# A change to a kernel

A Trainium2 kernel in raw Bass. Each change is traced through the code before it is run; then its result is given, and at the end why.

## The inputs

The reference program's inputs, by name, type and shape:

~~~text
x: float32 [1250, 512]
src: int32 [20000]
dst: int32 [20000]
L0_gnn_W_self: float32 [512, 512]
L0_gnn_W_neigh: float32 [512, 512]
L0_gnn_b: float32 [512]
L0_mix_w_qkv: float32 [512, 1536]
L0_mix_w_proj: float32 [512, 512]
L0_mix_b_proj: float32 [512]
L0_ffn_w_gate: float32 [1408, 512]
L0_ffn_w_up: float32 [1408, 512]
L0_ffn_w_down: float32 [512, 1408]
~~~

## The kernel

This version passes the check below. Parts that the changes do not touch are left out, as marked.

~~~python
from contextlib import ExitStack
import concourse.bass as bass
from concourse import mybir
F32 = mybir.dt.float32
F32R = mybir.dt.float32r
F16 = mybir.dt.float16
I32 = mybir.dt.int32
ALU = mybir.AluOpType
ACT = mybir.ActivationFunctionType
AX_X = mybir.AxisListType.X
P = 128
N = 1250
D = 512
KC = D // P
NT = (N + P - 1) // P
ROWS = [min(P, N - i * P) for i in range(NT)]
CHUNKS = [(0, 512), (512, 1024), (1024, N)]
CH = len(CHUNKS)
TILES_PER_CHUNK = 512 // P
HEAD = 64
EDGES = 20000
COLS = 2
UK = 125
UNIT = COLS * UK
RING = 4
UNITS = EDGES // UNIT
SRC_W = NT * P
FFN = 1408
FT = FFN // P
UNITS_W = 3 * FT
LN_EPS = 1e-5
Q_EPS = 1e-5
Z_EPS = 1e-6
NORM_EPS = 1e-12
SLOPE = 0.01
BIG = 999.0
PASSES = [(0, 0), (0, 1), (1, 0)]
def gnn_mix_ffn_kernel(nc, x, src, dst, W_self, W_neigh, b, w_qkv, w_proj, b_proj, w_gate, w_up, w_down, out):
    ctx = ExitStack()
    with ctx:
        arena = 16512
        def at(name, shape, dt, offset):
            return nc.alloc_sbuf_tensor_at(name, shape, dt, offset=arena + offset)
        def sem(name):
            return ctx.enter_context(nc.semaphore(name))
        x_sb = at("x_sb", [P, NT, D], F32, 0)
        XT = 20480
        xnT = [at("xnT_h", [P, KC, N], F32R, XT), at("xnT_l", [P, KC, N], F32R, XT + 20000)]
        wdT = [[None] * FT, [None] * FT]
        WB = 60544
        raw_w = at("raw_w", [P, 2, KC, D], F32, WB)
        WS = WB + 16384
# ... lines 53 to 55 left out
        pn = [at("pn_h", [P, NT, D], F32R, R1), at("pn_l", [P, NT, D], F32R, R1 + 20480)]
# ... lines 57 to 61 left out
        zero16 = at("zero16", [P, 512], F16, WS + 6656)
        dst_hot = at("dst_hot", [P, RING * COLS, P], F16, WS + 7680)
        cnt_sb = at("cnt_sb", [P, SRC_W], F32, WS + 9728)
        cnt = [at("cnt_h", [P, NT, P], F32R, WS + 16384), at("cnt_l", [P, NT, P], F32R, WS + 21504)]
        hT = [at("hT_h", [P, FT, N], F32R, WB), at("hT_l", [P, FT, N], F32R, WB + 55008)]
        WT = WB + 2 * 55008
        C0 = R2 + 20480
        guT = [[at(f"guT_{'hl'[q]}{s}", [P, KC, P], F32R, WT + 4096 * s + 2048 * q) for q in (0, 1)] for s in range(4)]
        first_at = [[WB + 10240, WB + 12288], [WB + 14336, C0 + 6144]]
        guT0 = [[at(f"guT0_{'hl'[q]}{s}", [P, KC, P], F32R, first_at[s][q]) for q in (0, 1)] for s in (0, 1)]
        for j in range(FT):
            base = XT + 4096 * j if j < 9 else WT + 4096 * (j - 9)
            for q in (0, 1):
                wdT[q][j] = at(f"wdT_{'hl'[q]}{j}", [P, D], F32R, base + 2048 * q)
        ex = at("ex", [P, 2, D], F32, C0)
        vx = at("vx", [P, 2, KC, P + 2], F32, C0 + 4096)
        kvb = at("kvb", [P, KC, P + 2], F32, C0 + 4096)
        xn = at("xn", [P, 2, D], F32, C0 + 8256)
        kf = at("kf", [P, 2, D], F32, C0 + 12352)
# ... lines 81 to 84 left out
        q_f = at("q_f", [P, 2, KC, P], F32, C1)
        edge = at("edge", [P, 2, COLS, UNITS], F32, C1 + 4096)
        ident = at("ident", [P, P], F32, C1 + 5376)
# ... lines 88 to 92 left out
        col = at("col", [P, 16], F32, small + 256)
        scal = at("scal", [P, 2, 3, KC], F32, small + 320)
        rdeg = at("rdeg", [P, NT], F32, small + 416)
# ... lines 96 to 110 left out
        ps = ctx.enter_context(nc.psum_tensor("ps", [P, 8, 512], F32))
# ... lines 112 to 139 left out
        mix_done, mix_added = sem("mix_done"), sem("mix_added")
        p_done, ph_ready, p_ready = sem("p_done"), sem("ph_ready"), sem("p_ready")
        s_done, s_ready = sem("s_done"), sem("s_ready")
# ... lines 143 to 146 left out
        a_copied, deg_ready = sem("a_copied"), sem("deg_ready")
        at_done, ah_ready, a_ready = sem("at_done"), sem("ah_ready"), sem("a_ready")
        msg_done, g_read, h_ready, ss_ready, nrm_ready = (sem("msg_done"), sem("g_read"), sem("h_ready"),
                                                         sem("ss_ready"), sem("nrm_ready"))
        st2_ready, sd2_ready, xn2_ready = sem("st2_ready"), sem("sd2_ready"), sem("xn2_ready")
        t2_done, t2h_ready, xn2T_ready = sem("t2_done"), sem("t2h_ready"), sem("xn2T_ready")
        f_in = [sem(f"f_in{s}") for s in range(3)]
        qa_ready, q_ready = sem("qa_ready"), sem("q_ready")
        ft_done, fh_ready, fw_ready = sem("ft_done"), sem("fh_ready"), sem("fw_ready")
        gu_done, silu_ready, hid_ready, hh_ready, hl_ready = (sem("gu_done"), sem("silu_ready"), sem("hid_ready"),
                                                             sem("hh_ready"), sem("hl_ready"))
        ffn1_done = sem("ffn1_done")
        down_done, y_final = sem("down_done"), sem("y_final")
        out_done = sem("out_done")
        dve_step, act_step, pool_step = sem("dve_step"), sem("act_step"), sem("pool_step")
        X_LOADS = [(0, 2), (2, 6), (6, NT - 1), (NT - 1, NT)]
        STAT_GROUPS = [(0, 2), (2, 6), (6, NT)]
        K_, V_, Q_, PROJ_, NEIGH_, SELF_ = range(6)
        W_BLOCKS = [w_qkv[:, D:2 * D], w_qkv[:, 2 * D:3 * D], w_qkv[:, 0:D], w_proj, W_neigh, W_self]
        def w_of(block, q):
            return w_hl[block % 3][q]
        T_BANK, K_BANK, V_BANK, ACC_BANK = 0, 2, 4, 6
        ATT_BANK = 4
        A_BANK, MSG_BANK, AT_BANK = 5, 2, 3
        PE_GU = 2
        def cols(i):
            return slice(i * P, i * P + ROWS[i])
        def counts_ps(width):
            return ps[:, A_BANK:A_BANK + 3, :].rearrange("p b n -> p (b n)")[:, 0:width]
        DEG = N
        AT_GROUPS = [(0, 4), (4, 8), (8, NT)]
        def head_rows(i, width):
            bank = ATT_BANK + 2 * (i % 2)
            return ps[0:ROWS[i], bank:bank + 2, :].rearrange("p b (h n) -> p (b h) n", h=2)[:, :, 0:width]
        def ffn_weight(u):
            if u < 2 * FT:
                w = (w_gate, w_up)[u % 2]
                return w[(u // 2) * P:(u // 2 + 1) * P, :].rearrange("p (k n) -> p k n", k=KC)
            j = u - 2 * FT
            return w_down.rearrange("(c p) f -> p c f", p=P)[:, :, j * P:(j + 1) * P]
        def gu_T(u, q):
            return guT0[u][q] if u < 2 else guT[u % 4][q]
        def ffn_weight_T(u, q):
            if u < 2 * FT:
                return gu_T(u, q)[:, :, :]
            return wdT[q][u - 2 * FT][:, :].rearrange("p (c n) -> p c n", c=KC)
        ATT_LAG, YT_LAG = 5, 7
        MIX_LAG = CH * KC
        def unit_of(i, offset):
            return nc.s_assert_within(i + offset, 0, UNITS - 1, skip_runtime_bounds_check_because=
                                      "a window's first unit is at least 0 and its last at most the last unit")
        def ring_slot(i):
            return nc.s_assert_within((i & (RING - 1)) * COLS, 0, (RING - 1) * COLS, skip_runtime_bounds_check_because=
                                      "the lowest bits of a step count number the ring's units")
        DOWN_A = 6
        LEAD = 2
        block = ctx.enter_context(nc.Block())
        @block.sync
        def _(sp):
            def load_x(g):
                i0, i1 = X_LOADS[g]
                if i1 < NT:
                    sp.dma_start(x_sb[:, i0:i1, :], x[i0 * P:i1 * P, :].rearrange("(i p) n -> p i n", p=P)
                                 ).then_inc(x_in[g], 16)
                else:
                    sp.dma_start(x_sb[0:ROWS[-1], i0, :], x[i0 * P:N, :]).then_inc(x_in[g], 16)
            def load_w(blk):
                sp.dma_start(raw_w[:, blk % 2], W_BLOCKS[blk].rearrange("(k p) n -> p k n", p=P)
                             ).then_inc(raw_in[blk % 2], 16)
            load_x(0)
            load_w(K_)
            load_w(V_)
            for g in range(1, len(X_LOADS)):
                load_x(g)
            sp.dma_start(bp_bc[:, :], b_proj.partition_broadcast(P)).then_inc(bias_in, 16)
            sp.dma_start(b_bc[:, :], b.partition_broadcast(P)).then_inc(bias_in, 16)
            sp.dma_start(edge_i[:, 0, :], src.rearrange("(m e) -> m e", e=UNIT)).then_inc(edge_in, 16)
            sp.dma_start(edge_i[:, 1, :], dst.rearrange("(m e) -> m e", e=UNIT)).then_inc(edge_in, 16)
            for blk in range(2, 6):
                if blk == 2:
                    sp.wait_ge(wk_ready, 1)
                else:
                    sp.wait_ge(w_ready, blk - 2)
                load_w(blk)
            sp.wait_ge(s_done, NT)
            for u in range(UNITS_W):
                if u >= 3:
                    sp.wait_ge(q_ready, u - 2)
                sp.dma_start(raw_f[:, u % 3], ffn_weight(u)).then_inc(f_in[u % 3], 16)
            for i in range(NT):
                sp.wait_ge(y_final, i + 1)
                sp.dma_start(out[i * P:i * P + ROWS[i], :], x_sb[0:ROWS[i], i, :]).then_inc(out_done, 16)
            sp.wait_ge(out_done, 16 * NT)
        @block.gpsimd
        def _(pool):
            steps = [0]
            def step(ins):
                steps[0] += 1
                ins.then_inc(pool_step, 1)
                pool.wait_ge(pool_step, steps[0])
            step(pool.iota(ident[:, :], pattern=[[1, P]], base=0, channel_multiplier=-1,
                           allow_small_or_imprecise_dtypes=True))
            pool.tensor_scalar(ident[:, :], ident[:, :], 0.0, None, ALU.is_equal).then_inc(consts, 1)
            pool.memset(vx[:, :, :, P:P + 2], 1.0).then_inc(consts, 1)
            step(pool.iota(prefix[:, :], pattern=[[1, NT + 1]], base=0, channel_multiplier=-1,
                           allow_small_or_imprecise_dtypes=True))
            pool.tensor_scalar(prefix[:, :], prefix[:, :], 0.0, None, ALU.is_gt).then_inc(consts, 1)
            pool.iota(thr[:, :], pattern=[[0, 1]], base=0, channel_multiplier=P,
                      allow_small_or_imprecise_dtypes=True).then_inc(consts, 1)
            pool.iota(unit_m[:, 0, :], pattern=[[1, UNITS]], base=-int(BIG), channel_multiplier=0,
                      allow_small_or_imprecise_dtypes=True).then_inc(consts, 1)
            pool.iota(unit_m[:, 1, :], pattern=[[1, UNITS]], base=1, channel_multiplier=0,
                      allow_small_or_imprecise_dtypes=True).then_inc(consts, 1)
            def w_low(blk):
                pool.wait_ge(wh_ready, blk + 1)
                pool.tensor_tensor(w_of(blk, 1)[:, :, :], raw_w[:, blk % 2], w_of(blk, 0)[:, :, :].bitcast(F32),
                                   ALU.subtract).then_inc(w_ready, 1)
            w_low(V_)
            w_low(Q_)
            pool.wait_ge(bias_in, 32)
            for i in range(NT):
                pool.wait_ge(xn_ready, i + 1)
                pool.tensor_tensor(x_sb[0:ROWS[i], i, :], x_sb[0:ROWS[i], i, :], bp_bc[0:ROWS[i], :],
                                   ALU.add).then_inc(xb_ready, 1)
            pool.wait_ge(acc_done, NT)
            pool.memset(kvb[:, :, :], 0.0).then_inc(kv_zero, 1)
            w_low(PROJ_)
            w_low(NEIGH_)
            w_low(SELF_)
            pool.wait_ge(w_used, 4)
            pool.iota(iota[:, :], pattern=[[1, SRC_W]], base=0, channel_multiplier=0,
                      allow_small_or_imprecise_dtypes=True).then_inc(gnn_const, 1)
            pool.memset(zero16[:, :], 0.0).then_inc(gnn_const, 1)
            pool.wait_ge(w_ready, SELF_)
            pool.memset(src_hot[:, :, N:SRC_W], 1.0).then_inc(gnn_const, 1)
            def quant_diff(u):
                pool.wait_ge(qa_ready, u + 1)
                if u >= 2:
                    pool.wait_ge(ft_done, u - 1)
                pool.tensor_tensor(q_f[:, u % 2], q_f[:, u % 2], raw_f[:, u % 3], ALU.subtract).then_inc(q_ready, 1)
            for u in range(LEAD):
                quant_diff(u)
            for j in range(FT):
                for c, (c0, c1) in enumerate(CHUNKS):
                    if c < 2:
                        quant_diff(2 * j + c + LEAD)
                    g = j * CH + c
                    pool.wait_ge(hh_ready, g + 1)
                    pool.tensor_tensor(hT[1][:, j, c0:c1], act_f[g % 3][:, 0:c1 - c0],
                                       hT[0][:, j, c0:c1].bitcast(F32), ALU.subtract).then_inc(hl_ready, 1)
            for u in range(2 * FT + LEAD, UNITS_W):
                quant_diff(u)
        @block.scalar
        def _(act):
            def w_high(blk):
                act.wait_ge(raw_in[blk % 2], 16 * (blk // 2 + 1))
                if blk >= 3:
                    act.wait_ge(w_used, blk - 2)
                act.activation(w_of(blk, 0)[:, :, :], raw_w[:, blk % 2], ACT.Copy).then_inc(wh_ready, 1)
            def std(g):
                i0, i1 = STAT_GROUPS[g]
                act.wait_ge(stat_done, g + 1)
                act.activation(rstd[:, i0:i1], mv[:, i0:i1, 1], ACT.Sqrt, bias=eps_c[:, 0:1]).then_inc(std_done, 1)
            def high_T(i, done, dest, ready):
                act.wait_ge(done, i + 1)
                act.activation(dest[0][:, :, cols(i)], ps[:, T_BANK + i % 2, :].rearrange(
                    "p (k n) -> p k n", k=KC)[:, :, 0:ROWS[i]], ACT.Copy).then_inc(ready, 1)
# ... lines 314 to 358 left out
            for i in range(NT):
                r = ROWS[i]
                act.wait_ge(p_done, i + 1)
                act.activation(pn[0][0:r, i, :], ps[0:r, V_BANK + i % 2, :], ACT.Copy).then_inc(ph_ready, 1)
            def counts_copy(d):
                act.wait_ge(a_done, d + 1)
                if d >= 1:
                    act.wait_ge(at_done, 3 * d)
                    act.wait_ge(deg_ready, d)
                act.activation(cnt_sb[:, 0:DEG + 1], counts_ps(DEG + 1), ACT.Copy).then_inc(a_copied, 1)
            def counts_high(d):
                for n, (b0, b1) in enumerate(AT_GROUPS):
                    act.wait_ge(at_done, 3 * d + n + 1)
                    act.activation(cnt[0][:, b0:b1, :], ps[:, AT_BANK + (3 * d + n) % 2, 0:(b1 - b0) * P].rearrange(
                        "p (k n) -> p k n", k=b1 - b0), ACT.Copy).then_inc(ah_ready, 1)
            def norm_parts(d):
                r = ROWS[d]
                act.wait_ge(h_ready, d + 1)
                act.activation(ps[0:r, MSG_BANK, :], kf[0:r, d % 2], ACT.Square, accum_out=col[0:r, d % 2:d % 2 + 1]
                               ).then_inc(act_step, 1)
                act.wait_ge(act_step, d + 1)
                act.activation(col[0:r, 2 + d % 2:3 + d % 2], col[0:r, d % 2:d % 2 + 1], ACT.Sqrt).then_inc(ss_ready, 1)
                act.wait_ge(st2_ready, d + 1)
                act.activation(col[0:r, 4 + d % 2:5 + d % 2], mv2[0:r, d % 2, 1:2], ACT.Sqrt, bias=eps_c[0:r, 0:1]
                               ).then_inc(sd2_ready, 1)
            for s in range(NT + 1):
                if s < NT:
                    counts_copy(s)
                if s >= 3:
                    high_T(s - 3, t2_done, xnT, t2h_ready)
                if s >= 2:
                    norm_parts(s - 2)
                if s < NT:
                    counts_high(s)
            def weight_high(u):
                act.wait_ge(ft_done, u + 1)
                if u < 2 * FT and u >= 6:
                    act.wait_ge(gu_done, 2 * CH * ((u - 4) // 2) + 2 * CH)
                if u == 2 * FT:
                    act.wait_ge(ffn1_done, 1)
                act.activation(ffn_weight_T(u, 0), ps[:, T_BANK + u % 2, :].rearrange("p (k n) -> p k n", k=KC),
                               ACT.Copy).then_inc(fh_ready, 1)
            high_T(NT - 2, t2_done, xnT, t2h_ready)
            for u in range(LEAD):
                weight_high(u)
            norm_parts(NT - 1)
            for j in range(FT):
                for c, (c0, c1) in enumerate(CHUNKS):
                    if j == 0 and c == 2:
                        high_T(NT - 1, t2_done, xnT, t2h_ready)
                    g = j * CH + c
                    w = c1 - c0
                    act.wait_ge(gu_done, 2 * g + 1)
                    if g >= 3:
                        act.wait_ge(hl_ready, g - 2)
                    act.activation(act_f[g % 3][:, 0:w], ps[:, PE_GU + c, 0:w], ACT.Silu).then_inc(silu_ready, 1)
                    act.wait_ge(hid_ready, g + 1)
                    act.activation(hT[0][:, j, c0:c1], act_f[g % 3][:, 0:w], ACT.Copy).then_inc(hh_ready, 1)
                    if c < 2 and 2 * j + c + LEAD < 2 * FT:
                        weight_high(2 * j + c + LEAD)
            for u in range(2 * FT, UNITS_W):
                weight_high(u)
        @block.vector
        def _(dve):
            steps = [0]
            def step(ins):
                steps[0] += 1
                ins.then_inc(dve_step, 1)
                dve.wait_ge(dve_step, steps[0])
# ... lines 428 to 438 left out
            def one_over_std(g):
                i0, i1 = STAT_GROUPS[g]
                dve.wait_ge(std_done, g + 1)
                step(dve.reciprocal(rstd[:, i0:i1], rstd[:, i0:i1]))
# ... lines 443 to 456 left out
            def low_T(i, high_done, dest, ready):
                dve.wait_ge(high_done, i + 1)
                dve.tensor_tensor(dest[1][:, :, cols(i)], ps[:, T_BANK + i % 2, :].rearrange(
                    "p (k n) -> p k n", k=KC)[:, :, 0:ROWS[i]], dest[0][:, :, cols(i)].bitcast(F32),
                    ALU.subtract).then_inc(ready, 1)
# ... lines 462 to 560 left out
            def hot_rows(d):
                first = dve.value_load(wreg[0:1, 0, d:d + 1], min_val=0, max_val=UNITS * NT)
                last = dve.value_load(wreg[0:1, 0, d + 1:d + 2], min_val=1, max_val=UNITS * NT)
                offset = dve.value_load(wreg[0:1, 1, d:d + 1], min_val=-UNITS * NT, max_val=UNITS)
                with dve.Fori(first, last) as i:
                    m = unit_of(i, offset)
                    slot = ring_slot(i)
                    dve.wait_ge(hot_free, i + 1)
                    dve.tensor_tensor(dst_hot[0:UK, bass.ds(slot, COLS), :],
                                      iota[0:UK, d * P:(d + 1) * P].unsqueeze(1).to_broadcast([UK, COLS, P]),
                                      edge[0:UK, 1, :, bass.ds(m, 1)].to_broadcast([UK, COLS, P]), ALU.is_equal)
                    for k in range(COLS):
                        last_ = dve.tensor_scalar(src_hot[0:UK, bass.ds(slot + k, 1), 0:N], iota[0:UK, 0:N],
                                                  edge[0:UK, 0, k, bass.ds(m, 1)], None, ALU.is_equal)
                    last_.then_inc(hot_ready, 1)
            def degree(d):
                dve.wait_ge(a_copied, d + 1)
                step(dve.tensor_scalar(col[:, 6:7], cnt_sb[:, DEG:DEG + 1], 1.0, None, ALU.max))
                dve.reciprocal(rdeg[:, d:d + 1], col[:, 6:7]).then_inc(deg_ready, 1)
            def counts_low(d):
                for n, (b0, b1) in enumerate(AT_GROUPS):
                    dve.wait_ge(ah_ready, 3 * d + n + 1)
                    dve.tensor_tensor(cnt[1][:, b0:b1, :], ps[:, AT_BANK + (3 * d + n) % 2, 0:(b1 - b0) * P].rearrange(
                        "p (k n) -> p k n", k=b1 - b0), cnt[0][:, b0:b1, :].bitcast(F32),
                        ALU.subtract).then_inc(a_ready, 1)
            def node_update(d):
                r = ROWS[d]
                s = d % 2
                dve.wait_ge(msg_done, d + 1)
                dve.wait_ge(deg_ready, d + 1)
                step(dve.scalar_tensor_tensor(out=kf[0:r, s], in0=ps[0:r, MSG_BANK, :], scalar=rdeg[0:r, d:d + 1],
                                              in1=self_sb[0:r, d, :], op0=ALU.mult, op1=ALU.add))
                dve.scalar_tensor_tensor(out=kf[0:r, s], in0=kf[0:r, s], scalar=SLOPE, in1=kf[0:r, s],
                                         op0=ALU.mult, op1=ALU.max).then_inc(h_ready, 1)
                dve.wait_ge(h_ready, d + 1)
                dve.wait_ge(ss_ready, d + 1)
                step(dve.tensor_scalar(col[0:r, 8:9], col[0:r, 2 + s:3 + s], NORM_EPS, None, ALU.max))
                step(dve.reciprocal(col[0:r, 9:10], col[0:r, 8:9]))
                step(dve.scalar_tensor_tensor(out=x_sb[0:r, d, :], in0=kf[0:r, s], scalar=col[0:r, 9:10],
                                              in1=x_sb[0:r, d, :], op0=ALU.mult, op1=ALU.add))
                step(dve.bn_stats(stats[0:r, s, :], x_sb[0:r, d, :]))
                dve.bn_aggr(mv2[0:r, s, :], stats[0:r, s, :]).then_inc(st2_ready, 1)
                dve.wait_ge(st2_ready, d + 1)
                dve.wait_ge(sd2_ready, d + 1)
                step(dve.reciprocal(col[0:r, 10:11], col[0:r, 4 + s:5 + s]))
                if d >= 2:
                    dve.wait_ge(t2_done, d - 1)
                dve.tensor_scalar(xn[0:r, s], x_sb[0:r, d, :], mv2[0:r, s, 0:1], col[0:r, 10:11],
                                  ALU.subtract, ALU.mult).then_inc(xn2_ready, 1)
            def quantize(u):
                s = u % 3
                m = u % 2
                dve.wait_ge(f_in[s], 16 * (u // 3 + 1))
                step(dve.tensor_reduce(scal[:, m, 0, :], raw_f[:, s], AX_X, ALU.add, apply_absolute_value=True))
                step(dve.tensor_scalar(scal[:, m, 0, :], scal[:, m, 0, :], 1.0 / P, Q_EPS, ALU.mult, ALU.add))
                dve.tensor_scalar(scal[:, m, 1, :], scal[:, m, 0, :], 0.5, None, ALU.mult)
                step(dve.tensor_scalar(scal[:, m, 2, :], scal[:, m, 0, :], -0.5, None, ALU.mult))
                if u >= 2:
                    dve.wait_ge(ft_done, u - 1)
                for c in range(KC):
                    dve.tensor_scalar(q_f[:, m, c, :], raw_f[:, s, c, :], scal[:, m, 1, c:c + 1],
                                      scal[:, m, 0, c:c + 1], ALU.is_gt, ALU.mult)
                for c in range(KC):
                    last = dve.tensor_scalar(raw_f[:, s, c, :], raw_f[:, s, c, :], scal[:, m, 2, c:c + 1],
                                             scal[:, m, 0, c:c + 1], ALU.is_lt, ALU.mult)
                last.then_inc(qa_ready, 1)
            def weight_low(u):
                dve.wait_ge(fh_ready, u + 1)
                dve.tensor_tensor(ffn_weight_T(u, 1), ps[:, T_BANK + u % 2, :].rearrange("p (k n) -> p k n", k=KC),
                                  ffn_weight_T(u, 0).bitcast(F32), ALU.subtract).then_inc(fw_ready, 1)
            for s in range(NT + 1):
                if s < NT:
                    hot_rows(s)
                if s >= 3:
                    low_T(s - 3, t2h_ready, xnT, xn2T_ready)
                if s >= NT - 1:
                    quantize(s - NT + 1)
                if s >= 2:
                    node_update(s - 2)
                if s < NT:
                    degree(s)
                    counts_low(s)
            low_T(NT - 2, t2h_ready, xnT, xn2T_ready)
            for u in range(LEAD):
                weight_low(u)
            node_update(NT - 1)
            for u in range(LEAD, 2 * LEAD):
                quantize(u)
            for j in range(FT):
                for c, (c0, c1) in enumerate(CHUNKS):
                    if j == 0 and c == 2:
                        low_T(NT - 1, t2h_ready, xnT, xn2T_ready)
                    g = j * CH + c
                    w = c1 - c0
                    dve.wait_ge(gu_done, 2 * g + 2)
                    dve.wait_ge(silu_ready, g + 1)
                    dve.tensor_tensor(act_f[g % 3][:, 0:w], ps[:, PE_GU + CH + c, 0:w], act_f[g % 3][:, 0:w],
                                      ALU.mult).then_inc(hid_ready, 1)
                    u = 2 * j + c + LEAD
                    if c < 2 and u < 2 * FT:
                        weight_low(u)
                        quantize(u + LEAD)
            for u in range(2 * FT, UNITS_W):
# ... lines 664 to 672 left out
        def _(pe):
            def transposes(i, source, bank):
                r = ROWS[i]
                for k in range(KC):
                    last = pe.transpose(ps[:, bank, k * P:k * P + r], source[0:r, k * P:(k + 1) * P], ident[0:r, 0:r])
                return last
            def product(out_, pairs):
                n = 0
                for lhs, rhs in pairs:
                    for ql, qr in PASSES:
                        last = pe.matmul(out_, lhs(ql), rhs(qr), start=(n == 0), stop=(n == 3 * len(pairs) - 1))
                        n += 1
                return last
            def node_rows(i, blk, bank, left=xnT):
                return product(ps[0:ROWS[i], bank, :],
                               [(lambda q, k=k: left[q][:, k, cols(i)], lambda q, k=k: w_of(blk, q)[:, k, :])
                                for k in range(KC)])
# ... lines 690 to 799 left out
            def count_edges(d):
                if d == 0:
                    pe.wait_ge(gnn_const, 3)
                    pe.wait_ge(p_ready, NT)
                    pe.sem_inc(hot_free, RING)
                else:
                    pe.wait_ge(a_copied, d)
                for bank in range(3):
                    pe.matmul(ps[:, A_BANK + bank, :], zero16[:, 0:P], zero16[:, :], start=True, stop=False,
                              skip_group_check=True)
                first = pe.value_load(wreg[0:1, 0, d:d + 1], min_val=0, max_val=UNITS * NT)
                last_ = pe.value_load(wreg[0:1, 0, d + 1:d + 2], min_val=1, max_val=UNITS * NT)
                with pe.Fori(first, last_) as i:
                    slot = ring_slot(i)
                    pe.wait_ge(hot_ready, i + 1)
                    for k in range(COLS):
                        for n0 in (0, 512, 1024):
                            n1 = min(n0 + 512, N + 2)
                            hot = pe.matmul(ps[:, A_BANK + n0 // 512, 0:n1 - n0],
                                            dst_hot[0:UK, bass.ds(slot + k, 1), :],
                                            src_hot[0:UK, bass.ds(slot + k, 1), n0:n1],
                                            start=False, stop=False, skip_group_check=True)
                    hot.then_inc(hot_free, 1)
                for bank in range(3):
                    last = pe.matmul(ps[:, A_BANK + bank, 0:2], zero16[:, 0:P], zero16[:, 0:2], start=False, stop=True,
                                     skip_group_check=True)
                last.then_inc(a_done, 1)
            def counts_T(d):
                for n, (b0, b1) in enumerate(AT_GROUPS):
                    if n == 0:
                        pe.wait_ge(a_copied, d + 1)
                    if 3 * d + n < 2:
                        pe.wait_ge(mix_added, NT)
                    else:
                        pe.wait_ge(a_ready, 3 * d + n - 1)
                    for s in range(b0, b1):
                        last = pe.transpose(ps[0:ROWS[s], AT_BANK + (3 * d + n) % 2, (s - b0) * P:(s - b0 + 1) * P],
                                            cnt_sb[:, s * P:s * P + ROWS[s]], ident[:, :])
                    last.then_inc(at_done, 1)
            def messages(d):
                pe.wait_ge(a_ready, 3 * d + 3)
                if d == 0:
                    pe.wait_ge(mix_added, NT)
                else:
                    pe.wait_ge(ss_ready, d)
                product(ps[0:ROWS[d], MSG_BANK, :],
                        [(lambda q, s=s: cnt[q][0:ROWS[s], s, 0:ROWS[d]], lambda q, s=s: pn[q][0:ROWS[s], s, :])
                         for s in range(NT)]).then_inc(msg_done, 1)
            def normed_T(d, bank_read, count):
                pe.wait_ge(xn2_ready, d + 1)
                pe.wait_ge(bank_read, count)
                transposes(d, xn[:, d % 2, :], T_BANK + d % 2).then_inc(t2_done, 1)
            for s in range(NT + 1):
                if s < NT:
                    count_edges(s)
                if s >= 1:
                    messages(s - 1)
                if s < NT:
                    counts_T(s)
                if s >= 2:
                    d = s - 2
                    if d < 2:
                        normed_T(d, s_ready, NT)
                    else:
                        normed_T(d, xn2T_ready, d - 1)
            def weight_T(u):
                pe.wait_ge(q_ready, u + 1)
                if u < 2:
                    pe.wait_ge(xn2T_ready, NT - 1)
                else:
                    pe.wait_ge(fw_ready, u - 1)
                if u == 5:
                    pe.wait_ge(xn2T_ready, NT)
                for k in range(KC):
                    last = pe.transpose(ps[:, T_BANK + u % 2, k * P:(k + 1) * P], q_f[:, u % 2, k, :], ident[:, :])
                last.then_inc(ft_done, 1)
            def gate_up(j, c):
                c0, c1 = CHUNKS[c]
                g = j * CH + c
                pe.wait_ge(fw_ready, 2 * j + 2)
                for part in range(2):
                    if part == 0 and j > 0:
                        pe.wait_ge(hid_ready, g - CH + 1)
                    elif part == 0:
                        pe.wait_ge(xn2T_ready, min(NT, TILES_PER_CHUNK * (c + 1)))
                        if c == 0:
                            pe.wait_ge(ss_ready, NT)
                    last = product(ps[:, PE_GU + part * CH + c, 0:c1 - c0],
                                   [(lambda q, k=k: gu_T(2 * j + part, q)[:, k, :],
                                     lambda q, k=k: xnT[q][:, k, c0:c1]) for k in range(KC)])
                    last.then_inc(gu_done, 1)
            for u in range(LEAD):
                weight_T(u)
            for j in range(FT):
                for c in range(CH):
                    if j == 0 and c == 2:
                        normed_T(NT - 1, fw_ready, 4)
                    gate_up(j, c)
                    if c < 2:
                        weight_T(2 * j + c + LEAD)
            pe.wait_ge(gu_done, 2 * CH * FT)
            pe.sem_inc(ffn1_done, 1)
            def down(i, j):
                for n, (ql, qr) in enumerate(PASSES):
                    last = pe.matmul(ps[0:ROWS[i], PE_GU + i % DOWN_A, :], hT[ql][:, j, cols(i)], wdT[qr][j][:, :],
                                     start=(j == 0 and n == 0), stop=(j == FT - 1 and n == 2))
                if j == FT - 1:
                    last.then_inc(down_done, 1)
            pe.wait_ge(hl_ready, CH * FT)
            for j in range(FT):
                pe.wait_ge(fw_ready, 2 * FT + j + 1)
                for i in range(DOWN_A):
                    down(i, j)
                if 2 * FT + j + LEAD < UNITS_W:
                    weight_T(2 * FT + j + LEAD)
            for i in range(DOWN_A, NT):
# ... lines 916 to 918 left out
_INS = ['x', 'src', 'dst', 'L0_gnn_W_self', 'L0_gnn_W_neigh', 'L0_gnn_b', 'L0_mix_w_qkv', 'L0_mix_w_proj',
        'L0_mix_b_proj', 'L0_ffn_w_gate', 'L0_ffn_w_up', 'L0_ffn_w_down']
def kernel(**inputs):
# ... lines 922 to 927 left out
    for name in _INS:
        a = _np.ascontiguousarray(inputs[name])
        arrays[f"in_{name}"] = a
        args.append(nc.dram_tensor(f"in_{name}", a.shape, _mybir.dt.from_np(a.dtype), kind="ExternalInput").ap())
    args.append(nc.dram_tensor("out_0", (N, D), _mybir.dt.float32, kind="ExternalOutput").ap())
# ... lines 933 to 936 left out
~~~

## The check

Each version is built for the chip and then run in the instruction-level simulator with its race detector on. The run must end, and the outputs must be finite and agree with the reference within bounds. A version can fail by a data race, a semaphore race, a deadlock, NaN or inf, wrong values, a read of memory that it has not written, or a refusal by the build. The simulator fills memory that was never written with NaN and refuses most reads of bytes that still belong to an earlier tile.

## Change 1, to the kernel above

~~~diff
--- before.py
+++ after.py
@@ -62,6 +62,7 @@
         zero16 = at("zero16", [P, 512], F16, WS + 6656)
         dst_hot = at("dst_hot", [P, RING * COLS, P], F16, WS + 7680)
         cnt_sb = at("cnt_sb", [P, SRC_W], F32, WS + 9728)
+        junk = at("junk", [P, D], F16, WS + 14848)
         cnt = [at("cnt_h", [P, NT, P], F32R, WS + 16384), at("cnt_l", [P, NT, P], F32R, WS + 21504)]
         hT = [at("hT_h", [P, FT, N], F32R, WB), at("hT_l", [P, FT, N], F32R, WB + 55008)]
         WT = WB + 2 * 55008
@@ -70,7 +71,7 @@
         first_at = [[WB + 10240, WB + 12288], [WB + 14336, C0 + 6144]]
         guT0 = [[at(f"guT0_{'hl'[q]}{s}", [P, KC, P], F32R, first_at[s][q]) for q in (0, 1)] for s in (0, 1)]
         for j in range(FT):
-            base = XT + 4096 * j if j < 9 else WT + 4096 * (j - 9)
+            base = C0 + 6144 if j == 0 else XT + 4096 * (j - 1) if j < 10 else WT
             for q in (0, 1):
                 wdT[q][j] = at(f"wdT_{'hl'[q]}{j}", [P, D], F32R, base + 2048 * q)
         ex = at("ex", [P, 2, D], F32, C0)
@@ -159,6 +160,7 @@
         down_done, y_final = sem("down_done"), sem("y_final")
         out_done = sem("out_done")
         dve_step, act_step, pool_step = sem("dve_step"), sem("act_step"), sem("pool_step")
+        LEAD = 2
         X_LOADS = [(0, 2), (2, 6), (6, NT - 1), (NT - 1, NT)]
         STAT_GROUPS = [(0, 2), (2, 6), (6, NT)]
         K_, V_, Q_, PROJ_, NEIGH_, SELF_ = range(6)
@@ -167,12 +169,21 @@
             return w_hl[block % 3][q]
         T_BANK, K_BANK, V_BANK, ACC_BANK = 0, 2, 4, 6
         ATT_BANK = 4
-        A_BANK, MSG_BANK, AT_BANK = 5, 2, 3
+        A_BANK, AT_BANK = 5, 3
         PE_GU = 2
         def cols(i):
             return slice(i * P, i * P + ROWS[i])
         def counts_ps(width):
             return ps[:, A_BANK:A_BANK + 3, :].rearrange("p b n -> p (b n)")[:, 0:width]
+        def msg_bank(d):
+            return 2 - d % 2
+        def next_weight(j, c):
+            if j == 0:
+                return LEAD + c - 1 if c >= 1 else None
+            return 2 * j + c + LEAD if c < 2 else None
+        def weight_bank(u):
+            return AT_BANK + u if u < LEAD else T_BANK + u % 2
+        EARLY_QUANT = (6, 7)
         DEG = N
         AT_GROUPS = [(0, 4), (4, 8), (8, NT)]
         def head_rows(i, width):
@@ -199,7 +210,6 @@
             return nc.s_assert_within((i & (RING - 1)) * COLS, 0, (RING - 1) * COLS, skip_runtime_bounds_check_because=
                                       "the lowest bits of a step count number the ring's units")
         DOWN_A = 6
-        LEAD = 2
         block = ctx.enter_context(nc.Block())
         @block.sync
         def _(sp):
@@ -284,16 +294,17 @@
                 if u >= 2:
                     pool.wait_ge(ft_done, u - 1)
                 pool.tensor_tensor(q_f[:, u % 2], q_f[:, u % 2], raw_f[:, u % 3], ALU.subtract).then_inc(q_ready, 1)
-            for u in range(LEAD):
+            for u in range(2 * LEAD):
                 quant_diff(u)
             for j in range(FT):
                 for c, (c0, c1) in enumerate(CHUNKS):
-                    if c < 2:
-                        quant_diff(2 * j + c + LEAD)
                     g = j * CH + c
                     pool.wait_ge(hh_ready, g + 1)
                     pool.tensor_tensor(hT[1][:, j, c0:c1], act_f[g % 3][:, 0:c1 - c0],
                                        hT[0][:, j, c0:c1].bitcast(F32), ALU.subtract).then_inc(hl_ready, 1)
+                    u = next_weight(j, c)
+                    if u is not None and u < 2 * FT:
+                        quant_diff(u + LEAD)
             for u in range(2 * FT + LEAD, UNITS_W):
                 quant_diff(u)
         @block.scalar
@@ -366,46 +377,55 @@
                     act.wait_ge(at_done, 3 * d)
                     act.wait_ge(deg_ready, d)
                 act.activation(cnt_sb[:, 0:DEG + 1], counts_ps(DEG + 1), ACT.Copy).then_inc(a_copied, 1)
-            def counts_high(d):
-                for n, (b0, b1) in enumerate(AT_GROUPS):
-                    act.wait_ge(at_done, 3 * d + n + 1)
-                    act.activation(cnt[0][:, b0:b1, :], ps[:, AT_BANK + (3 * d + n) % 2, 0:(b1 - b0) * P].rearrange(
-                        "p (k n) -> p k n", k=b1 - b0), ACT.Copy).then_inc(ah_ready, 1)
-            def norm_parts(d):
+            def counts_high(d, n):
+                b0, b1 = AT_GROUPS[n]
+                act.wait_ge(at_done, 3 * d + n + 1)
+                act.activation(cnt[0][:, b0:b1, :], ps[:, AT_BANK + (3 * d + n) % 2, 0:(b1 - b0) * P].rearrange(
+                    "p (k n) -> p k n", k=b1 - b0), ACT.Copy).then_inc(ah_ready, 1)
+            def normed_high_T(d):
+                act.wait_ge(t2_done, d + 1)
+                act.activation(xnT[0][:, :, cols(d)], ps[:, T_BANK, :].rearrange(
+                    "p (k n) -> p k n", k=KC)[:, :, 0:ROWS[d]], ACT.Copy).then_inc(t2h_ready, 1)
+            def norm_of(d):
                 r = ROWS[d]
                 act.wait_ge(h_ready, d + 1)
-                act.activation(ps[0:r, MSG_BANK, :], kf[0:r, d % 2], ACT.Square, accum_out=col[0:r, d % 2:d % 2 + 1]
+                act.activation(junk[0:r, :], kf[0:r, d % 2], ACT.Square, accum_out=col[0:r, d % 2:d % 2 + 1]
                                ).then_inc(act_step, 1)
                 act.wait_ge(act_step, d + 1)
                 act.activation(col[0:r, 2 + d % 2:3 + d % 2], col[0:r, d % 2:d % 2 + 1], ACT.Sqrt).then_inc(ss_ready, 1)
+            def std2(d):
+                r = ROWS[d]
                 act.wait_ge(st2_ready, d + 1)
                 act.activation(col[0:r, 4 + d % 2:5 + d % 2], mv2[0:r, d % 2, 1:2], ACT.Sqrt, bias=eps_c[0:r, 0:1]
                                ).then_inc(sd2_ready, 1)
             for s in range(NT + 1):
+                if s >= 2:
+                    norm_of(s - 2)
+                if s >= 1:
+                    counts_high(s - 1, 2)
                 if s < NT:
                     counts_copy(s)
+                    counts_high(s, 0)
+                    counts_high(s, 1)
+                if s >= 2:
+                    std2(s - 2)
                 if s >= 3:
-                    high_T(s - 3, t2_done, xnT, t2h_ready)
-                if s >= 2:
-                    norm_parts(s - 2)
-                if s < NT:
-                    counts_high(s)
+                    normed_high_T(s - 3)
             def weight_high(u):
                 act.wait_ge(ft_done, u + 1)
                 if u < 2 * FT and u >= 6:
                     act.wait_ge(gu_done, 2 * CH * ((u - 4) // 2) + 2 * CH)
-                if u == 2 * FT:
+                if u == 2 * FT + 1:
                     act.wait_ge(ffn1_done, 1)
-                act.activation(ffn_weight_T(u, 0), ps[:, T_BANK + u % 2, :].rearrange("p (k n) -> p k n", k=KC),
+                act.activation(ffn_weight_T(u, 0), ps[:, weight_bank(u), :].rearrange("p (k n) -> p k n", k=KC),
                                ACT.Copy).then_inc(fh_ready, 1)
-            high_T(NT - 2, t2_done, xnT, t2h_ready)
             for u in range(LEAD):
                 weight_high(u)
-            norm_parts(NT - 1)
+            norm_of(NT - 1)
+            std2(NT - 1)
+            normed_high_T(NT - 2)
             for j in range(FT):
                 for c, (c0, c1) in enumerate(CHUNKS):
-                    if j == 0 and c == 2:
-                        high_T(NT - 1, t2_done, xnT, t2h_ready)
                     g = j * CH + c
                     w = c1 - c0
                     act.wait_ge(gu_done, 2 * g + 1)
@@ -414,8 +434,11 @@
                     act.activation(act_f[g % 3][:, 0:w], ps[:, PE_GU + c, 0:w], ACT.Silu).then_inc(silu_ready, 1)
                     act.wait_ge(hid_ready, g + 1)
                     act.activation(hT[0][:, j, c0:c1], act_f[g % 3][:, 0:w], ACT.Copy).then_inc(hh_ready, 1)
-                    if c < 2 and 2 * j + c + LEAD < 2 * FT:
-                        weight_high(2 * j + c + LEAD)
+                    if g == 0:
+                        normed_high_T(NT - 1)
+                    u = next_weight(j, c)
+                    if u is not None and u < 2 * FT:
+                        weight_high(u)
             for u in range(2 * FT, UNITS_W):
                 weight_high(u)
         @block.vector
@@ -577,21 +600,29 @@
                 dve.wait_ge(a_copied, d + 1)
                 step(dve.tensor_scalar(col[:, 6:7], cnt_sb[:, DEG:DEG + 1], 1.0, None, ALU.max))
                 dve.reciprocal(rdeg[:, d:d + 1], col[:, 6:7]).then_inc(deg_ready, 1)
-            def counts_low(d):
-                for n, (b0, b1) in enumerate(AT_GROUPS):
-                    dve.wait_ge(ah_ready, 3 * d + n + 1)
-                    dve.tensor_tensor(cnt[1][:, b0:b1, :], ps[:, AT_BANK + (3 * d + n) % 2, 0:(b1 - b0) * P].rearrange(
-                        "p (k n) -> p k n", k=b1 - b0), cnt[0][:, b0:b1, :].bitcast(F32),
-                        ALU.subtract).then_inc(a_ready, 1)
-            def node_update(d):
+            def counts_low(d, n):
+                b0, b1 = AT_GROUPS[n]
+                dve.wait_ge(ah_ready, 3 * d + n + 1)
+                dve.tensor_tensor(cnt[1][:, b0:b1, :], ps[:, AT_BANK + (3 * d + n) % 2, 0:(b1 - b0) * P].rearrange(
+                    "p (k n) -> p k n", k=b1 - b0), cnt[0][:, b0:b1, :].bitcast(F32), ALU.subtract).then_inc(a_ready, 1)
+            def normed_low_T(d):
+                dve.wait_ge(t2h_ready, d + 1)
+                dve.tensor_tensor(xnT[1][:, :, cols(d)], ps[:, T_BANK, :].rearrange(
+                    "p (k n) -> p k n", k=KC)[:, :, 0:ROWS[d]], xnT[0][:, :, cols(d)].bitcast(F32),
+                    ALU.subtract).then_inc(xn2T_ready, 1)
+            def hidden_node(d):
                 r = ROWS[d]
                 s = d % 2
                 dve.wait_ge(msg_done, d + 1)
                 dve.wait_ge(deg_ready, d + 1)
-                step(dve.scalar_tensor_tensor(out=kf[0:r, s], in0=ps[0:r, MSG_BANK, :], scalar=rdeg[0:r, d:d + 1],
-                                              in1=self_sb[0:r, d, :], op0=ALU.mult, op1=ALU.add))
+                dve.scalar_tensor_tensor(out=kf[0:r, s], in0=ps[0:r, msg_bank(d), :], scalar=rdeg[0:r, d:d + 1],
+                                         in1=self_sb[0:r, d, :], op0=ALU.mult, op1=ALU.add).then_inc(g_read, 1)
+                dve.wait_ge(g_read, d + 1)
                 dve.scalar_tensor_tensor(out=kf[0:r, s], in0=kf[0:r, s], scalar=SLOPE, in1=kf[0:r, s],
                                          op0=ALU.mult, op1=ALU.max).then_inc(h_ready, 1)
+            def add_normed(d):
+                r = ROWS[d]
+                s = d % 2
                 dve.wait_ge(h_ready, d + 1)
                 dve.wait_ge(ss_ready, d + 1)
                 step(dve.tensor_scalar(col[0:r, 8:9], col[0:r, 2 + s:3 + s], NORM_EPS, None, ALU.max))
@@ -600,6 +631,9 @@
                                               in1=x_sb[0:r, d, :], op0=ALU.mult, op1=ALU.add))
                 step(dve.bn_stats(stats[0:r, s, :], x_sb[0:r, d, :]))
                 dve.bn_aggr(mv2[0:r, s, :], stats[0:r, s, :]).then_inc(st2_ready, 1)
+            def layer_norm2(d):
+                r = ROWS[d]
+                s = d % 2
                 dve.wait_ge(st2_ready, d + 1)
                 dve.wait_ge(sd2_ready, d + 1)
                 step(dve.reciprocal(col[0:r, 10:11], col[0:r, 4 + s:5 + s]))
@@ -626,38 +660,49 @@
                 last.then_inc(qa_ready, 1)
             def weight_low(u):
                 dve.wait_ge(fh_ready, u + 1)
-                dve.tensor_tensor(ffn_weight_T(u, 1), ps[:, T_BANK + u % 2, :].rearrange("p (k n) -> p k n", k=KC),
+                dve.tensor_tensor(ffn_weight_T(u, 1), ps[:, weight_bank(u), :].rearrange("p (k n) -> p k n", k=KC),
                                   ffn_weight_T(u, 0).bitcast(F32), ALU.subtract).then_inc(fw_ready, 1)
             for s in range(NT + 1):
                 if s < NT:
                     hot_rows(s)
+                if s >= 1:
+                    counts_low(s - 1, 0)
+                    counts_low(s - 1, 1)
+                    degree(s - 1)
+                if s >= 2:
+                    hidden_node(s - 2)
+                if s >= 1:
+                    counts_low(s - 1, 2)
+                if s >= 4:
+                    normed_low_T(s - 4)
                 if s >= 3:
-                    low_T(s - 3, t2h_ready, xnT, xn2T_ready)
-                if s >= NT - 1:
-                    quantize(s - NT + 1)
+                    layer_norm2(s - 3)
                 if s >= 2:
-                    node_update(s - 2)
-                if s < NT:
-                    degree(s)
-                    counts_low(s)
-            low_T(NT - 2, t2h_ready, xnT, xn2T_ready)
+                    add_normed(s - 2)
+                if s in EARLY_QUANT:
+                    quantize(EARLY_QUANT.index(s))
             for u in range(LEAD):
                 weight_low(u)
-            node_update(NT - 1)
+            normed_low_T(NT - 3)
+            hidden_node(NT - 1)
+            layer_norm2(NT - 2)
+            add_normed(NT - 1)
+            layer_norm2(NT - 1)
+            normed_low_T(NT - 2)
             for u in range(LEAD, 2 * LEAD):
                 quantize(u)
             for j in range(FT):
                 for c, (c0, c1) in enumerate(CHUNKS):
-                    if j == 0 and c == 2:
-                        low_T(NT - 1, t2h_ready, xnT, xn2T_ready)
                     g = j * CH + c
                     w = c1 - c0
                     dve.wait_ge(gu_done, 2 * g + 2)
                     dve.wait_ge(silu_ready, g + 1)
                     dve.tensor_tensor(act_f[g % 3][:, 0:w], ps[:, PE_GU + CH + c, 0:w], act_f[g % 3][:, 0:w],
                                       ALU.mult).then_inc(hid_ready, 1)
-                    u = 2 * j + c + LEAD
-                    if c < 2 and u < 2 * FT:
+                    if g == 0:
+                        normed_low_T(NT - 1)
+                    u = next_weight(j, c)
+                    if u is not None and u < 2 * FT:
                         weight_low(u)
                         quantize(u + LEAD)
             for u in range(2 * FT, UNITS_W):
@@ -824,66 +869,75 @@
                     last = pe.matmul(ps[:, A_BANK + bank, 0:2], zero16[:, 0:P], zero16[:, 0:2], start=False, stop=True,
                                      skip_group_check=True)
                 last.then_inc(a_done, 1)
-            def counts_T(d):
-                for n, (b0, b1) in enumerate(AT_GROUPS):
-                    if n == 0:
-                        pe.wait_ge(a_copied, d + 1)
-                    if 3 * d + n < 2:
-                        pe.wait_ge(mix_added, NT)
-                    else:
-                        pe.wait_ge(a_ready, 3 * d + n - 1)
-                    for s in range(b0, b1):
-                        last = pe.transpose(ps[0:ROWS[s], AT_BANK + (3 * d + n) % 2, (s - b0) * P:(s - b0 + 1) * P],
-                                            cnt_sb[:, s * P:s * P + ROWS[s]], ident[:, :])
-                    last.then_inc(at_done, 1)
+            def counts_T(d, n):
+                b0, b1 = AT_GROUPS[n]
+                pe.wait_ge(a_copied, d + 1)
+                if 3 * d + n == 0:
+                    pe.wait_ge(mix_added, NT)
+                elif 3 * d + n >= 2:
+                    pe.wait_ge(a_ready, 3 * d + n - 1)
+                for s in range(b0, b1):
+                    last = pe.transpose(ps[0:ROWS[s], AT_BANK + (3 * d + n) % 2, (s - b0) * P:(s - b0 + 1) * P],
+                                        cnt_sb[:, s * P:s * P + ROWS[s]], ident[:, :])
+                last.then_inc(at_done, 1)
             def messages(d):
-                pe.wait_ge(a_ready, 3 * d + 3)
                 if d == 0:
                     pe.wait_ge(mix_added, NT)
+                elif d == 1:
+                    pe.wait_ge(s_ready, NT)
                 else:
-                    pe.wait_ge(ss_ready, d)
-                product(ps[0:ROWS[d], MSG_BANK, :],
-                        [(lambda q, s=s: cnt[q][0:ROWS[s], s, 0:ROWS[d]], lambda q, s=s: pn[q][0:ROWS[s], s, :])
-                         for s in range(NT)]).then_inc(msg_done, 1)
-            def normed_T(d, bank_read, count):
+                    pe.wait_ge(g_read, d - 1)
+                for s in range(NT):
+                    for n in range(len(AT_GROUPS)):
+                        if s == AT_GROUPS[n][0]:
+                            pe.wait_ge(a_ready, 3 * d + n + 1)
+                    for q, (ql, qr) in enumerate(PASSES):
+                        last = pe.matmul(ps[0:ROWS[d], msg_bank(d), :], cnt[ql][0:ROWS[s], s, 0:ROWS[d]],
+                                         pn[qr][0:ROWS[s], s, :], start=(s == 0 and q == 0),
+                                         stop=(s == NT - 1 and q == len(PASSES) - 1))
+                last.then_inc(msg_done, 1)
+            def normed_T(d):
                 pe.wait_ge(xn2_ready, d + 1)
-                pe.wait_ge(bank_read, count)
-                transposes(d, xn[:, d % 2, :], T_BANK + d % 2).then_inc(t2_done, 1)
+                if d == 0:
+                    pe.wait_ge(s_ready, NT)
+                else:
+                    pe.wait_ge(xn2T_ready, d)
+                transposes(d, xn[:, d % 2, :], T_BANK).then_inc(t2_done, 1)
             for s in range(NT + 1):
                 if s < NT:
                     count_edges(s)
                 if s >= 1:
+                    counts_T(s - 1, 2)
                     messages(s - 1)
                 if s < NT:
-                    counts_T(s)
-                if s >= 2:
-                    d = s - 2
-                    if d < 2:
-                        normed_T(d, s_ready, NT)
-                    else:
-                        normed_T(d, xn2T_ready, d - 1)
+                    counts_T(s, 0)
+                    counts_T(s, 1)
+                if s >= 3:
+                    normed_T(s - 3)
             def weight_T(u):
                 pe.wait_ge(q_ready, u + 1)
-                if u < 2:
-                    pe.wait_ge(xn2T_ready, NT - 1)
-                else:
+                if u == LEAD:
+                    pe.wait_ge(xn2T_ready, NT)
+                elif u == LEAD + 1:
+                    pe.wait_ge(g_read, NT)
+                elif u > LEAD + 1:
                     pe.wait_ge(fw_ready, u - 1)
-                if u == 5:
-                    pe.wait_ge(xn2T_ready, NT)
                 for k in range(KC):
-                    last = pe.transpose(ps[:, T_BANK + u % 2, k * P:(k + 1) * P], q_f[:, u % 2, k, :], ident[:, :])
+                    last = pe.transpose(ps[:, weight_bank(u), k * P:(k + 1) * P], q_f[:, u % 2, k, :], ident[:, :])
                 last.then_inc(ft_done, 1)
             def gate_up(j, c):
                 c0, c1 = CHUNKS[c]
                 g = j * CH + c
-                pe.wait_ge(fw_ready, 2 * j + 2)
                 for part in range(2):
+                    pe.wait_ge(fw_ready, 2 * j + part + 1)
                     if part == 0 and j > 0:
                         pe.wait_ge(hid_ready, g - CH + 1)
                     elif part == 0:
                         pe.wait_ge(xn2T_ready, min(NT, TILES_PER_CHUNK * (c + 1)))
                         if c == 0:
-                            pe.wait_ge(ss_ready, NT)
+                            pe.wait_ge(g_read, NT - 1)
+                        else:
+                            pe.wait_ge(fw_ready, c)
                     last = product(ps[:, PE_GU + part * CH + c, 0:c1 - c0],
                                    [(lambda q, k=k: gu_T(2 * j + part, q)[:, k, :],
                                      lambda q, k=k: xnT[q][:, k, c0:c1]) for k in range(KC)])
@@ -892,11 +946,12 @@
                 weight_T(u)
             for j in range(FT):
                 for c in range(CH):
-                    if j == 0 and c == 2:
-                        normed_T(NT - 1, fw_ready, 4)
                     gate_up(j, c)
-                    if c < 2:
-                        weight_T(2 * j + c + LEAD)
+                    if j == 0 and c < 2:
+                        normed_T(NT - 2 + c)
+                    u = next_weight(j, c)
+                    if u is not None:
+                        weight_T(u)
             pe.wait_ge(gu_done, 2 * CH * FT)
             pe.sem_inc(ffn1_done, 1)
             def down(i, j):
@@ -905,10 +960,12 @@
                                      start=(j == 0 and n == 0), stop=(j == FT - 1 and n == 2))
                 if j == FT - 1:
                     last.then_inc(down_done, 1)
-            pe.wait_ge(hl_ready, CH * FT)
             for j in range(FT):
                 pe.wait_ge(fw_ready, 2 * FT + j + 1)
+                pe.wait_ge(hl_ready, CH * (j + 1))
                 for i in range(DOWN_A):
+                    if j == 0:
+                        pe.wait_ge(hid_ready, CH * (FT - 1) + i % CH + 1)
                     down(i, j)
                 if 2 * FT + j + LEAD < UNITS_W:
                     weight_T(2 * FT + j + LEAD)
~~~

### Trace

1. Hunks in order.
 - Adds `junk` (F16, 1024 bytes) at WS+14848.
 - Moves `wdT[.][0]` to C0+6144, j=1..9 to XT+4096*(j-1), j=10 to WT.
 - Moves `LEAD`; adds `msg_bank` (banks 2/1), `next_weight`, `weight_bank` (u=0,1 in banks 3,4), `EARLY_QUANT`.
 - Pool: four quant_diffs first, then `quant_diff(u + LEAD)` after the low product where `next_weight` gives a u below 2 * FT.
 - ACT: splits `counts_high`, `norm_of`, `std2`; normed high part from bank 0 only; `ffn1_done` wait moves from u=22 to u=23.
 - DVE: splits `counts_low`, `hidden_node` (`g_read`), `add_normed`, `layer_norm2`; reorders; quantizes at s=6,7.
 - PE: `counts_T(d, n)`, messages with per-group waits, normed_T lagged by 3, new waits in weight_T, gate_up and down.

2. `junk` bytes. `cnt_sb` is 1280*4=5120 bytes, so it ends at WS+14848. `junk` ends at WS+15872; `cnt` starts at WS+16384. Later `hT_h` (5000 bytes per j from WB) reaches WB+31232 only at j=6, written by ACT long after `norm_of(9)`. The buffers in lines 57 to 61 are left out; no printed name lies in the gap. The early `w_hl` space may cover it, but `norm_of(0)` needs h_ready 1, thus messages(0), which waits `mix_added` NT. The accumulator goes to F32 `col`; ACT computes in FP32 and its sum is over fp32 results, so an F16 element output loses nothing used. An inf would need |kf| above 255.

3. `wdT` bytes. j=0: high C0+6144..8192, low C0+8192..10240. The low part overlaps `xn` (C0+8256..12352), the high part is `guT0_l1`. Is either live at u=22? `weight_high(22)` waits ft_done 23; PE issues weight_T(22) after gate_up(10,0), and matmuls complete in program order, so gate_up(0,*) and normed_T(9) are over. j=1..9 covers XT..XT+36864 over `xnT`, and j=10 covers `guT[0]`; both come after `if u == 2 * FT + 1: act.wait_ge(ffn1_done, 1)`. `kf` at C0+12352 is untouched.

4. Main loop, s=0 and 1. PE: count_edges(0), counts_T(0,0) bank 3, counts_T(0,1) bank 4. The second has no `mix_added` wait of its own, but (0,0) just passed it. ACT copies and makes high 0,1. s=1: DVE fills the ring, lows 0,1, degree(0). PE: count_edges(1) with a_copied 1, counts_T(0,2) with a_ready 1, messages(0) up to a_ready 3. ACT counts_high(0,2) sits before counts_copy(1), whose at_done 3 PE gives after count_edges(1). DVE `counts_low(0, 2)` then gives a_ready 3. No cycle.

5. Middle trip, s=5. DVE: hot_rows(5), low(4,0), low(4,1), degree(4), hidden_node(3), low(4,2), normed_low_T(1), layer_norm2(2), add_normed(3). hidden_node(3) needs msg_done 4, PE's s=4. normed_low_T(1) needs t2h_ready 2, ACT's s=4 end, from normed_T(1) at PE s=4. That one needs xn2_ready 2 (layer_norm2(1), DVE s=4) and xn2T_ready 1 (DVE s=4). layer_norm2(2) needs sd2_ready 3, from std2(2) on ACT s=4, whose st2_ready 3 comes from add_normed(2) at DVE s=4. ACT norm_of(3) at s=5 needs h_ready 4 of the same DVE step, before DVE waits for anything behind it. counts_copy(5) needs a_done 6, at_done 15, deg_ready 5; all are reached, and DVE can complete hot_rows(5) because PE frees the ring with only a_copied 5 owed.

6. Do the counts buffers survive? `counts_high(s,0)` overwrites cnt_h tiles 0..3 that messages(s-1) reads; it waits at_done 3s+1, and PE issues counts_T(s,0) after messages(s-1). `cnt_sb` is rewritten only after at_done 3s and `deg_ready` s. Bank reuse: counts_T number m waits a_ready m-1, so the reader of m-2 is done, ACT before it via ah_ready.

7. Message banks. Odd d now uses bank 1, previously a normed bank. messages(1) waits `s_ready` NT, which guarded normed_T(0),(1) there before. messages(d) for d>=2 waits `g_read` d-1, the read of d-2. normed_T uses bank 0 alone and waits xn2T_ready d. Distinct banks, ordered reuse.

8. Two-slot scratch. kf slot of d=2 is written at DVE s=4; norm_of(0) has finished, since add_normed(0) waited ss_ready 1 at s=2. col[2+s] at norm_of(2) waits h_ready 3, after add_normed(0)'s stepped read. mv2[0] is rewritten by add_normed(2) at s=4, after layer_norm2(0) waited sd2_ready 1 at s=3. col[4] at std2(2) waits st2_ready 3, after the s=3 reciprocal. xn slot: `dve.wait_ge(t2_done, d - 1)`. In hidden_node the lost `step` is replaced by `dve.wait_ge(g_read, d + 1)`, so kf's read after write stays covered; add_normed keeps the h_ready wait.

9. Early quantize at s=6,7. raw_f loads depend on `s_done` NT as before and `f_in` is awaited. q_f (C1..C1+4096) does not touch `edge` at C1+4096. Lines 81 to 84 are left out, so another alias at C1 cannot be checked.

10. Leaving the loop. weight_T(0), bank 3: last count use is number 28; weight_T(1), bank 4: number 29. messages(9) waited a_ready 30, covering both. gate_up(0,0) writes banks 2 and 5: bank 2 last held messages(8), covered by g_read 9; bank 5 was copied before counts_T(9,0). gate_up(0,1) takes bank 3 with fw_ready 1, gate_up(0,2) bank 4 with fw_ready 2. DVE reads each after ACT, so fw_ready covers both.

11. Deadlock at the transition? DVE: weight_low(0,1), normed_low_T(7), hidden_node(9), layer_norm2(8), add_normed(9), layer_norm2(9), normed_low_T(8), quantize(2,3). ACT: weight_high(0,1), norm_of(9), std2(9), normed_high_T(8). normed_T(8) comes after gate_up(0,0), which needs xn2T_ready 4, g_read 9 and fw_ready 2, all given. layer_norm2(9) needs t2_done 8, i.e. normed_T(7), in PE's loop. Then normed_T(9) follows gate_up(0,1) with xn2T_ready 9; ACT and DVE pick it up right after g=0. weight_T(2) waits xn2T_ready 10 and q_ready 3, given by Pool before its loop. weight_T(3), bank 1, waits g_read 10.

12. Weight sequence. `next_weight`: 2,3 at (0,1),(0,2); 4,5 at j=1; 20,21 at j=9; 22,23 at j=10 on PE only. quantize and quant_diff run 4..23, then Pool resumes at 24. weight_T(4) needs q_ready 5, from Pool at g=1, before PE's (1,0) result is needed. weight_high(6) waits gu_done 12, all of j=1, and comes after gate_up(2,0). gate_up(1,0) needs fw_ready 3 then 4, from g=1 and g=2.

13. Down part. At j=0 bank 2+i waits hid_ready 30+i%3+1: i=0 and i=3 are the two banks of g=30, i=5 of g=32. The removed `hl_ready` 33 wait is replaced by `hl_ready, CH * (j + 1)` per j, covering hT columns of all chunks in that j. fw_ready 23+j covers wdT[j]. The tail lines are partly left out.

14. Weighing. No fault was met. The riskiest new access is messages on bank 1 beside the lagged normed transposes, closed by `pe.wait_ge(g_read, d - 1)` with `s_ready` NT for d=1. What remains open is unseen aliases of `junk` and q_f and the F16 scratch. The forecast is a pass.

Verdict before the run: it passes the check (chance of passing: 82 in 100).

### Result

The version passed the check.

## Why change 1 passed

A near version deadlocked:

~~~text
DeadlockException: Deadlock detected!
simulate(): machine quiescent with 22 timeline(s) still parked — deadlock:
  core 0 I-168: parked on SemWait { wait: SyncWait { sync_type: semaphore, id: 174, ant_name: Some("q_ready"), wait_mode: sem_ge_imm, wait_value: Some(1), wait_reg: None }, receive_overhead_ns: 0 }
  core 0 I-1702: parked on SemWait { wait: SyncWait { sync_type: semaphore, id: 157, ant_name: Some("ah_ready"), wait_mode: sem_ge_imm, wait_value: Some(6), wait_reg: None }, receive_overhead_ns: 7 }
[cut]
~~~

From that version to this one:

~~~diff
--- before.py
+++ after.py
@@ -387,5 +387,5 @@
                 act.activation(xnT[0][:, :, cols(d)], ps[:, T_BANK, :].rearrange(
                     "p (k n) -> p k n", k=KC)[:, :, 0:ROWS[d]], ACT.Copy).then_inc(t2h_ready, 1)
-            def norm_parts(d):
+            def norm_of(d):
                 r = ROWS[d]
                 act.wait_ge(h_ready, d + 1)
@@ -394,4 +394,6 @@
                 act.wait_ge(act_step, d + 1)
                 act.activation(col[0:r, 2 + d % 2:3 + d % 2], col[0:r, d % 2:d % 2 + 1], ACT.Sqrt).then_inc(ss_ready, 1)
+            def std2(d):
+                r = ROWS[d]
                 act.wait_ge(st2_ready, d + 1)
                 act.activation(col[0:r, 4 + d % 2:5 + d % 2], mv2[0:r, d % 2, 1:2], ACT.Sqrt, bias=eps_c[0:r, 0:1]
@@ -399,5 +401,5 @@
             for s in range(NT + 1):
                 if s >= 2:
-                    norm_parts(s - 2)
+                    norm_of(s - 2)
                 if s >= 1:
                     counts_high(s - 1, 2)
@@ -406,4 +408,6 @@
                     counts_high(s, 0)
                     counts_high(s, 1)
+                if s >= 2:
+                    std2(s - 2)
                 if s >= 3:
                     normed_high_T(s - 3)
@@ -418,5 +422,6 @@
             for u in range(LEAD):
                 weight_high(u)
-            norm_parts(NT - 1)
+            norm_of(NT - 1)
+            std2(NT - 1)
             normed_high_T(NT - 2)
             for j in range(FT):
@@ -942,7 +947,7 @@
             for j in range(FT):
                 for c in range(CH):
-                    if j == 0 and c >= 1:
-                        normed_T(NT - CH + c)
                     gate_up(j, c)
+                    if j == 0 and c < 2:
+                        normed_T(NT - 2 + c)
                     u = next_weight(j, c)
                     if u is not None:
~~~

The easiest place to break was the order on the ACT and DVE queues inside one trip. DVE at trip s runs `hidden_node(s - 2)`, then `counts_low(s - 1, 2)`, and only later `add_normed(s - 2)`, which raises `st2_ready`. ACT must therefore issue `counts_high(s - 1, 2)` before it waits for `st2_ready`. `std2(s - 2)`, placed after the counts copies, ensures that.

The near version's `norm_parts(s - 2)` held the `st2_ready` wait ahead of `counts_high(s - 1, 2)`. At s=2 ACT waits for `st2_ready` 1, from `add_normed(0)`. DVE waits in front of it for `ah_ready` 3*1+2+1 = 6, from `counts_high(1, 2)`. The message shows I-1702 parked on `ah_ready` 6, exactly that value; the ACT partner is likely, as the printed message does not name it.

The near version held a second cycle behind this one (not run). PE issued `weight_T(2)` after `gate_up(0,1)`, waiting for `xn2T_ready` NT, while `normed_T(9)` came only at c=2. The new `normed_T(NT - 2 + c)` after `gate_up` puts it first.

The deciding rule, that a wait blocks what follows it on its engine's queue, fits the message and the strict FIFO that the Trainium skill gives for ScalarE and VectorE.

On a chip. No chip run of this version is shown, and a pass in the simulator leaves that open.

The trace in hindsight. The forecast was right. Step 5 decided the first risk: of DVE's counts `norm_of(3)` waits only for `h_ready` 4, and `std2(2)` stands apart, after the counts copies. Step 11 closed the second, with `normed_T(9)` issued before `weight_T(2)`. Step 14 called the bank 1 reuse the riskiest access, while the near run shows that the queue order was the tighter point. Steps 2 and 9 left aliases in unprinted lines open, for `junk` and `q_f`; the pass settles those and the F16 scratch for this check only.

To carry over. When a helper with several waits is moved within interleaved loops on two in-order engines, check each wait separately: its producer must not stand on the other queue behind a wait for something this engine issues later.
